# A change to a kernel

A Trainium2 kernel in Tile for eight cores. Each change is traced through the code before it is run; then its result is given, and at the end why.

## The inputs

From the reference program:

~~~python
kernel_name = 'mk_conv_preact_d2_conv_nchw256_746050'
~~~

The reference program's inputs, by name, type and shape, before any split over the cores:

~~~text
x: bfloat16 [8, 256, 128, 128]
L0_conv_Wp: bfloat16 [512, 256]
L0_conv_bp: bfloat16 [512]
L0_conv_Wm: bfloat16 [256, 256]
L0_conv_bm: bfloat16 [256]
L0_conv_alpha: bfloat16 [1]
L0_conv_beta: bfloat16 [1]
L1_conv_w1: bfloat16 [16, 256]
L1_conv_w2: bfloat16 [256, 16]
~~~

## The kernel

This version passes the check below.

~~~python
import numpy as np
from concourse import mybir
import concourse.bass as bass
from concourse.libnrt import get_dma_mask_from_physical, PhysicalAddress, logical_to_physical_core_id
BF = mybir.dt.bfloat16
F32 = mybir.dt.float32
ACTF = mybir.ActivationFunctionType
ALU = mybir.AluOpType
AX = mybir.AxisListType
NARM = 128
def input_shard_spec():
    return {"x": (None, None, ("core_a", "core_b"), "hbm")}
def _phys(arm, rank):
    tgt = arm.logical - arm.logical % 8 + rank
    return logical_to_physical_core_id(tgt, 0 if NARM == 128 else arm.logical // 128, trn_type="TRN2")
def _route(arm, rank):
    dst = logical_to_physical_core_id(arm.logical - arm.logical % 8 + rank, 0, trn_type="TRN2")
    pa = PhysicalAddress.from_phys(dst, node_id=arm.node_id_4)
    return pa, get_dma_mask_from_physical(arm.pa.phys, dst)
def _send(cc, arm, targets, src, sem):
    dsts = []
    for rank, ap in targets:
        pa, mask = _route(arm, rank)
        dsts.append(bass.Dst(ap, rid=pa.rid, pnc=pa.pnc, write_sem=sem.sem if hasattr(sem, "sem") else sem))
    cc.remote_dma_fused([bass.RemoteDMATransfer(dma_engine_mask=mask, src=src, dsts=dsts)])
def kernel(tc, ins, outs):
    from contextlib import ExitStack
    nc = tc.nc
    x, Wp, bp, Wm, bm = (ins[k] for k in ("x", "L0_conv_Wp", "L0_conv_bp", "L0_conv_Wm", "L0_conv_bm"))
    alpha, beta, w1, w2 = (ins[k] for k in ("L0_conv_alpha", "L0_conv_beta", "L1_conv_w1", "L1_conv_w2"))
    out = outs[0]
    NI = 8
    V, A, P, G = nc.vector, nc.scalar, nc.tensor, nc.gpsimd
    groups = [list(range(8))]
    pid = nc.sync.partition_id()
    is0 = nc.sync.snap(pid == 0)
    with ExitStack() as es:
        def pool(name, bufs):
            return es.enter_context(tc.sbuf_pool(name=name, bufs=bufs))
        def ppool(name, bufs):
            return es.enter_context(tc.psum_pool(name=name, bufs=bufs))
        const = pool("const", 1)
        xp = pool("xp", 5)
        ro_p = pool("ro", 2)
        yp_p = pool("yp", 2)
        sq_p = pool("sq", 2)
        bt_p = pool("bt", 7)
        oh_p = pool("oh", 5)
        land_p = pool("land", 3)
        w = pool("w", 2)
        u = pool("u", 1)
        sm = pool("sm", 2)
        ps_sim = ppool("ps_sim", 2)
        ps_bt = ppool("ps_bt", 2)
        ps_mm = ppool("ps_mm", 2)
        ps_ag = ppool("ps_ag", 1)
        ps_s = ppool("ps_s", 1)
        nc.scalar.preload_act_table_set("natural_log_exp_and_others")
        eyeb_np = np.eye(128, dtype=np.float32)
        grp_np = np.kron(np.eye(16), np.ones((8, 8))).astype(np.float32)
        b32_np = np.kron(np.eye(4), np.ones((32, 32))).astype(np.float32)
        cmask_np = np.zeros((128, 2, 2), np.float32)
        for pch in range(128):
            cmask_np[pch, (pch // 32) // 2, (pch // 32) % 2] = 1
        par_np = np.zeros((128, 4), np.float32)
        par_np[0::2, 0] = 1
        par_np[1::2, 1] = 1
        par_np[:, 2:4] = -par_np[:, 0:2]
        ex_np = np.zeros((128, 128), np.float32)
        ex_np[0:16] = grp_np[0:128:8]
        cst = np.concatenate([eyeb_np, grp_np, b32_np, cmask_np.reshape(128, 4), par_np, ex_np], axis=1)
        cst_sb = const.tile([128, 520], F32, name="cst_sb")
        nc.sync.dma_start(out=cst_sb[:], in_=nc.inline_tensor(cst, name="cst_all")[:, :])
        idf = cst_sb[:, 0:128]
        grp = cst_sb[:, 128:256]
        cmask = cst_sb[:, 384:388].rearrange("p (a b) -> p a b", a=2)
        exp16 = cst_sb[0:16, 392:520]
        par = cst_sb[:, 388:392]
        idb = const.tile([128, 128], BF, name="idb")
        V.tensor_copy(out=idb[:], in_=idf)
        b32 = const.tile([128, 128], BF, name="b32")
        V.tensor_copy(out=b32[:], in_=cst_sb[:, 256:384])
        dm = const.tile([128, 2], F32, name="dm")
        dg_np = np.zeros((8, 2), np.float32)
        for r in range(8):
            if r % 2 == r // 4:
                dg_np[r, (r // 2) % 2] = 1
        dgt = nc.inline_tensor(dg_np, name="dgt")
        nc.sync.dma_start(out=dm[:], in_=dgt[bass.ds(pid, 1), :].to_broadcast([128, 2]))
        pv_ = nc.vector.partition_id()
        hb = nc.vector.snap(pv_ % 2)
        hg = nc.gpsimd.snap(nc.gpsimd.partition_id() % 2)
        stg = land_p.tile([128, 7, 1024], BF, name="land")
        wst = stg[:, 0, 0:1024].rearrange("p (g c) -> p g c", g=4)
        nc.scalar.dma_start(out=wst, in_=Wp.rearrange("(g p) c -> p g c", p=128))
        wmst = stg[:, 1, 0:512].rearrange("p (g c) -> p g c", g=2)
        nc.scalar.dma_start(out=wmst, in_=Wm.rearrange("(g p) c -> p g c", p=128))
        w1st = stg[0:16, 2, 0:256]
        nc.scalar.dma_start(out=w1st, in_=w1[:, :])
        w2st = stg[:, 3, 0:32].rearrange("p (g c) -> p g c", g=2)
        nc.scalar.dma_start(out=w2st, in_=w2.rearrange("(g p) c -> p g c", p=128))
        bst = const.tile([128, 2], BF, name="bst")
        nc.scalar.dma_start(out=bst[:], in_=bm.rearrange("(g p) -> p g", p=128))
        bpp_st = const.tile([128, 2], BF, name="bpp_st")
        for fc in range(8):
            nc.scalar.dma_start(out=bpp_st[32 * (fc % 4):32 * (fc % 4) + 32, fc // 4:fc // 4 + 1],
                                in_=bp[64 * fc:64 * fc + 32].rearrange("(p o) -> p o", o=1))
        bpv_st = stg[:, 4, 0:512]
        nc.scalar.dma_start(out=bpv_st, in_=bp.rearrange("(o d) -> o d", o=1).to_broadcast([128, 512]))
        ab_st = const.tile([128, 2], BF, name="ab_st")
        nc.scalar.dma_start(out=ab_st[:, 0:1], in_=alpha.rearrange("(o f) -> o f", o=1).to_broadcast([128, 1]))
        nc.scalar.dma_start(out=ab_st[:, 1:2], in_=beta.rearrange("(o f) -> o f", o=1).to_broadcast([128, 1]))
        bmc = const.tile([128, 2], F32, name="bmc")
        V.tensor_copy(out=bmc[:], in_=bst[:])
        bpp = const.tile([128, 2], F32, name="bpp")
        V.tensor_copy(out=bpp[:], in_=bpp_st[:])
        bpv = const.tile([128, 4, 32], F32, name="bpv")
        bpv5 = bpv_st.rearrange("p (g f t j) -> p g f t j", g=4, f=2, t=2)
        V.tensor_scalar(out=bpv[:], in0=bpv5[:, :, 0, 1, :], scalar1=par[:, 0:1], scalar2=None, op0=ALU.mult)
        V.scalar_tensor_tensor(out=bpv[:], in0=bpv5[:, :, 1, 1, :], scalar=par[:, 1:2], in1=bpv[:], op0=ALU.mult, op1=ALU.add)
        abf = const.tile([128, 2], F32, name="abf")
        V.tensor_copy(out=abf[:], in_=ab_st[:])
        WpT = const.tile([128, 2, 2, 8, 32], BF, name="WpT")
        for g in range(4):
            pt = ps_bt.tile([128, 4, 128], BF, name="bt_ps")
            for a in range(2):
                P.transpose(pt[:, a, :], wst[:, g, 128 * a:128 * a + 128], idb[:])
            for a in range(2):
                for t in range(2):
                    V.tensor_copy(out=WpT[:, a, t, 2 * g:2 * g + 2, :],
                                  in_=pt[:, a, :].rearrange("p (f t j) -> p t f j", f=2, t=2)[:, t])
        WmT = const.tile([128, 2, 256], BF, name="WmT")
        for a in range(2):
            pt = ps_bt.tile([128, 4, 128], BF, name="bt_ps")
            for g in range(2):
                P.transpose(pt[:, g, :], wmst[:, g, 128 * a:128 * a + 128], idb[:])
            V.tensor_copy(out=WmT[:, a, :], in_=pt[:, 0:2, :].rearrange("p g d -> p (g d)"))
        w1T = const.tile([128, 2, 16], F32, name="w1T")
        w2T = const.tile([16, 2, 128], F32, name="w2T")
        pt = ps_bt.tile([128, 4, 128], BF, name="bt_ps")
        for a in range(2):
            P.transpose(pt[:, a, 0:16], w1st[:, 128 * a:128 * a + 128], idb[0:16, 0:16])
            P.transpose(pt[0:16, 2 + a, :], w2st[:, a, :], idb[:])
        V.tensor_copy(out=w1T[:], in_=pt[:, 0:2, 0:16])
        V.tensor_copy(out=w2T[:], in_=pt[0:16, 2:4, :])
        YV, CVS = [], []
        for i in range(5):
            t_ = const.tile([128, 2, 8, 33], BF, name=f"yv{i}")
            G.memset(t_[:, :, :, 32:33], 1.0)
            YV.append(t_)
        for i in range(2):
            t_ = const.tile([128, 4, 33], F32, name=f"cvs{i}")
            G.memset(t_[:, :, 32:33], 1.0)
            CVS.append(t_)
        Tbds = []
        for i in range(2):
            tb = const.tile([128, 4, 2, 32], BF, name=f"tbd{i}")
            G.memset(tb[:], 0.0)
            Tbds.append(tb)
        lnk = const.tile([128, 1], F32, name="lnk")
        V.memset(lnk[:], 10 * float(np.log(2.0)))
        S = {}
        NPIX = 1.0 / (8 * 128 * 128)
        def group_stats(mean, src4, r_):
            V.tensor_scalar(out=mean, in0=src4[:, 0:2], scalar1=NPIX, scalar2=None, op0=ALU.mult)
            t2 = sm.tile([128, 2], F32, name="gs_t2")
            V.scalar_tensor_tensor(out=t2[:], in0=mean, scalar=-1.0, in1=mean, op0=ALU.mult, op1=ALU.mult)
            V.scalar_tensor_tensor(out=t2[:], in0=src4[:, 2:4], scalar=NPIX, in1=t2[:], op0=ALU.mult, op1=ALU.add)
            V.tensor_scalar(out=t2[:], in0=t2[:], scalar1=0.0, scalar2=1e-5, op0=ALU.max, op1=ALU.add)
            A.activation(t2[:], t2[:], ACTF.Ln)
            A.activation(r_, t2[:], ACTF.Exp, scale=-0.5)
        ev = {}
        def at(slot, phase, fn, *args):
            ev.setdefault((slot, phase), []).append((fn, args))
        def load(n):
            d = S[n] = {}
            xt = d["xt"] = xp.tile([128, 2, 2, 1024], BF, name="xt")
            for a in range(2):
                nc.sync.dma_start(out=xt[:, :, a, :], in_=x[n, 128 * a:128 * a + 128].rearrange("p (k h) w -> p k (h w)", k=2))
        def px(n, a, b, ln=512):
            o = b * ln
            return S[n]["xt"][:, o // 1024, a, o % 1024:o % 1024 + ln]
        def p_pool(n, a):
            d = S[n]
            xt = d["xt"]
            if a == 0:
                d["own"] = w.tile([128, 64], F32, name="own")
                d["st1"] = sm.tile([128, 4], F32, name="st1")
            t1 = d["t1", a] = sq_p.tile([128, 4, 256], F32, name="v1a", tag="sq")
            for k in range(2):
                xa = xt[:, k, a, :].rearrange("p (h f) -> p h f", h=2)
                G.tensor_tensor(out=t1[:, 2 * k:2 * k + 2], in0=xa[:, :, 0:256], in1=xa[:, :, 256:512], op=ALU.add)
            G.tensor_tensor(out=t1[:, :, 0:128], in0=t1[:, :, 0:128], in1=t1[:, :, 128:256], op=ALU.add)
            G.tensor_tensor(out=t1[:, :, 0:64], in0=t1[:, :, 0:64], in1=t1[:, :, 64:128], op=ALU.add)
            A.activation(junk[:].rearrange("p (k f) -> p k f", k=2), xt[:, :, a, :], ACTF.Square, accum_out=d["st1"][:, 2 + a:3 + a])
        def p_red(n, a):
            d = S[n]
            V.tensor_reduce(out=d["own"][:, 32 * a:32 * a + 32].rearrange("p (g b) -> p g b", g=4),
                            in_=d.pop(("t1", a))[:, :, 0:64].rearrange("p g (b e) -> p g b e", e=8), axis=AX.X, op=ALU.add)
        def p_stat(n):
            d = S[n]
            own, st = d["own"], d["st1"]
            V.tensor_reduce(out=st[:, 0:2], in_=own[:].rearrange("p (a b) -> p a b", a=2), axis=AX.X, op=ALU.add)
            pss = ps_s.tile([128, 512], F32, name="small")
            P.matmul(pss[0:4, 0:16], lhsT=st[:], rhs=grp[:, 0:128:8], start=True, stop=True)
            pay = d["pay1"] = sm.tile([4, 16], F32, name="pay1")
            V.tensor_copy(out=pay[:], in_=pss[0:4, 0:16])
        def r1(n):
            d = S[n]
            pss = ps_s.tile([128, 512], F32, name="small")
            for R in range(8):
                P.matmul(pss[0:16, 0:4], lhsT=d["every"][:, R, :], rhs=idf[0:4, 0:4], start=(R == 0), stop=(R == 7))
            s4g = d["s4g"] = sm.tile([16, 4], F32, name="s4g")
            V.tensor_copy(out=s4g[:], in_=pss[0:16, 0:4])
            pb = d["pb"] = u.tile([128, 2, 64], BF, name="pb")
            V.tensor_scalar(out=pb[:].rearrange("p a (m s) -> p a m s", m=2), in0=d["pl"][:].rearrange("p m (a s) -> p a m s", a=2), scalar1=1.0 / 64, scalar2=None, op0=ALU.mult)
        def r2(n):
            d = S[n]
            pss = ps_s.tile([128, 512], F32, name="small")
            P.matmul(pss[:, 0:4], lhsT=exp16, rhs=d["s4g"][:], start=True, stop=True)
            s4 = sm.tile([128, 4], F32, name="s4")
            V.tensor_copy(out=s4[:], in_=pss[:, 0:4])
            mean = sm.tile([128, 2], F32, name="mean1")
            rr = d["rr"] = sm.tile([128, 2], F32, name="rr1")
            group_stats(mean[:], s4[:], rr[:])
            mm = d["mm"] = sm.tile([128, 2, 2], BF, name="mm")
            V.tensor_copy(out=mm[:, 0, :], in_=mean[:])
            V.tensor_tensor(out=mm[:, 1, :], in0=mean[:], in1=mm[:, 0, :], op=ALU.subtract)
        def r3(n):
            d = S[n]
            Ws = d["Ws"] = w.tile([128, 2, 512], BF, name="Ws")
            for a in range(2):
                V.tensor_scalar(out=Ws[:, a, :], in0=WpT[:, a].rearrange("p t f j -> p (t f j)"), scalar1=d["rr"][:, a:a + 1], scalar2=None, op0=ALU.mult)
        def r4(n):
            d = S[n]
            Ws, mm, pb = d["Ws"], d["mm"], d["pb"]
            psb = ps_s.tile([128, 512], F32, name="small")
            for g in range(2):
                for a in range(2):
                    P.matmul(psb[:, 2 * g:2 * g + 2], lhsT=Ws[:, a, 128 * g:128 * g + 128], rhs=mm[:, :, a], start=(a == 0 and g == 0), stop=(a == 1), skip_group_check=True)
            for h in range(2):
                for a in range(2):
                    P.matmul(psb[:, 256:512], lhsT=mm[:, h, a:a + 1].to_broadcast([128, 128]), rhs=Ws[:, a, 256:512], start=False, stop=(h == 1 and a == 1), skip_group_check=True)
            bpc = d["bpc"] = sm.tile([128, 2], F32, name="bpc")
            pb2 = psb[:, 0:4].rearrange("p (g h) -> p g h", g=2)
            V.tensor_tensor(out=bpc[:], in0=bpp[:], in1=pb2[:, :, 0], op=ALU.subtract)
            V.tensor_tensor(out=bpc[:], in0=bpc[:], in1=pb2[:, :, 1], op=ALU.subtract)
            bsel = d["bsel"] = w.tile([128, 4, 32], F32, name="bsel")
            pv = psb[:, 256:512].rearrange("p (g f j) -> p g f j", g=4, f=2)
            V.scalar_tensor_tensor(out=bsel[:], in0=pv[:, :, 0, :], scalar=par[:, 2:3], in1=bpv[:], op0=ALU.mult, op1=ALU.add)
            V.scalar_tensor_tensor(out=bsel[:], in0=pv[:, :, 1, :], scalar=par[:, 3:4], in1=bsel[:], op0=ALU.mult, op1=ALU.add)
        def r5(n):
            d = S[n]
            Ws, bpc, pb = d["Ws"], d["bpc"], d["pb"]
            psc = ps_s.tile([128, 512], F32, name="small")
            for g in range(2):
                for a in range(2):
                    P.matmul(psc[:, 64 * g:64 * g + 64], lhsT=Ws[:, a, 128 * g:128 * g + 128], rhs=pb[:, a],
                             start=(a == 0 and g == 0), stop=(a == 1), skip_group_check=True)
            cp = d["cp"] = u.tile([128, 128], F32, name="cp")
            csq = d["csq"] = u.tile([128, 128], BF, name="csq")
            for g in range(2):
                A.activation(cp[:, 64 * g:64 * g + 64], psc[:, 64 * g:64 * g + 64], ACTF.Identity, bias=bpc[:, g:g + 1])
                A.activation(csq[:, 64 * g:64 * g + 64], psc[:, 64 * g:64 * g + 64], ACTF.Square, bias=bpc[:, g:g + 1])
            pbd = d["pbd"] = u.tile([128, 2, 64, 2], BF, name="pbd")
            V.tensor_copy(out=pbd[:], in_=pb[:].rearrange("p a (s o) -> p a s o", o=1).to_broadcast([128, 2, 64, 2]))
        def r6(n):
            d = S[n]
            psn = ps_s.tile([128, 512], F32, name="small")
            P.matmul(psn[:, 0:128], lhsT=b32[:], rhs=d["csq"][:], start=True, stop=True)
            cn = d["cn"] = u.tile([128, 128], F32, name="cn")
            V.tensor_scalar(out=cn[:], in0=psn[:, 0:128], scalar1=1e-24, scalar2=float(2.0 ** 20), op0=ALU.max, op1=ALU.mult)
            A.activation(cn[:], cn[:], ACTF.Ln)
            A.activation(cn[:], cn[:], ACTF.Exp, scale=-0.5, bias=lnk[:])
        def r7(n):
            d = S[n]
            cn, cp = d["cn"], d["cp"]
            V.scalar_tensor_tensor(out=cn[:], in0=cn[:], scalar=abf[:, 0:1], in1=cp[:], op0=ALU.mult, op1=ALU.mult)
            cbd = d["cbd"] = w.tile([128, 2, 2, 64, 2], BF, name="cbd")
            for m in range(2):
                for fp in range(2):
                    A.activation(cbd[:, :, m, :, fp], cn[:].rearrange("p (g s) -> p g s", g=2), ACTF.Copy, scale=cmask[:, m, fp:fp + 1])
        def r8(n):
            d = S[n]
            pbd, Ws = d["pbd"], d["Ws"]
            psv = ps_s.tile([128, 512], F32, name="small")
            for a in range(2):
                P.matmul(psv[:, 0:256], lhsT=pbd[:, a].rearrange("p s o -> p (s o)"), rhs=Ws[:, a, 256:512], start=(a == 0), stop=(a == 1))
            cvs = d["cvs"] = CVS[n % 2]
            pv4 = psv[:, 0:256].rearrange("p (g f j) -> p g f j", g=4, f=2)
            A.activation(cvs[:, :, 0:32], pv4[:, :, 0, :], ACTF.Copy, scale=par[:, 0:1])
            V.scalar_tensor_tensor(out=cvs[:, :, 0:32], in0=pv4[:, :, 1, :], scalar=par[:, 1:2], in1=cvs[:, :, 0:32], op0=ALU.mult, op1=ALU.add)
        def yconv(n, b, g):
            d = S[n]
            if b % 2 == 0 and g == 0:
                d["yp", b // 2] = yp_p.tile([128, 2, 1024], BF, name="yp")
            if g == 0:
                d["ysq", b] = sq_p.tile([128, 2, 512], BF, name="ysq")
            yp, ysq = d["yp", b // 2], d["ysq", b]
            pm = ps_mm.tile([128, 512], F32, name="mm")
            for a in range(2):
                P.matmul(pm[:], lhsT=d["Ws"][:, a, 128 * g:128 * g + 128], rhs=px(n, a, b), start=(a == 0), stop=(a == 1))
            sl = slice(512 * (b % 2), 512 * (b % 2) + 512)
            A.activation(yp[:, g, sl], pm[:], ACTF.Identity, bias=d["bpc"][:, g:g + 1])
            if g == 0:
                V.tensor_tensor(out=ysq[:, g, :], in0=yp[:, g, sl], in1=yp[:, g, sl], op=ALU.mult)
            else:
                A.activation(ysq[:, g, :], pm[:], ACTF.Square, bias=d["bpc"][:, g:g + 1])
        def norm(n, b):
            d = S[n]
            ysq = d.pop(("ysq", b))
            psq = ps_s.tile([128, 512], F32, name="small")
            for q in range(4):
                for g in range(2):
                    P.matmul(psq[:, 8 * q + 4 * g:8 * q + 4 * g + 4], lhsT=ysq[:, g, 128 * q:128 * q + 128], rhs=b32[:, 0:128:32], start=(q == 0 and g == 0), stop=True, skip_group_check=True)
            inv = d["inv", b] = sm.tile([128, 32], F32, name="inv")
            V.tensor_scalar(out=inv[:], in0=psq[:, 0:32], scalar1=1e-24, scalar2=float(2.0 ** 20), op0=ALU.max, op1=ALU.mult)
            A.activation(inv[:], inv[:], ACTF.Ln)
            A.activation(inv[:], inv[:], ACTF.Exp, scale=-0.5, bias=lnk[:])
        def sim(n, t):
            d = S[n]
            q = t % 8
            pq = d["sim", t] = ps_sim.tile([128, 512], F32, name="sim")
            for g in range(2):
                P.matmul(pq[:, 256 * g:256 * g + 256], lhsT=d["yp", t // 8][:, g, 128 * q:128 * q + 128], rhs=d["cbd"][:, g].rearrange("p a s b -> p (a s b)"),
                         start=(g == 0), stop=True, skip_group_check=True)
        def maxeq(n, t):
            d = S[n]
            pq = d.pop(("sim", t))
            if t % 4 == 0:
                d["mx", t // 4] = sm.tile([128, 32], F32, name="mx")
            if t % 2 == 0:
                d["oh", t // 2] = oh_p.tile([128, 2, 512], BF, name="oh")
            mx, oh = d["mx", t // 4], d["oh", t // 2]
            j = 8 * (t % 4)
            V.tensor_reduce(out=mx[:, j:j + 8].rearrange("p (g f) -> p g f", f=2), in_=pq[:].rearrange("p (g s f) -> p g f s", g=4, f=2), axis=AX.X, op=ALU.max)
            mxb = mx[:, j:j + 8].rearrange("p (g o f) -> p g o f", g=4, o=1).to_broadcast([128, 4, 64, 2])
            V.tensor_tensor(out=oh[:, t % 2].rearrange("p (g s f) -> p g s f", g=4, f=2), in0=pq[:].rearrange("p (g s f) -> p g s f", g=4, f=2), in1=mxb, op=ALU.is_equal)
        def yval(n, pr):
            d = S[n]
            yv = d["yv", pr] = YV[(8 * n + pr) % 5]
            pm = ps_mm.tile([128, 512], F32, name="mm")
            for qq in range(2):
                for a in range(2):
                    P.matmul(pm[:, 256 * qq:256 * qq + 256], lhsT=px(n, a, 2 * pr + qq, 128), rhs=d["Ws"][:, a, 256:512],
                             start=(qq == 0 and a == 0), stop=(a == 1), skip_group_check=True)
            A.copy(out=yv[:, :, :, 0:32].rearrange("p t f j -> p (t f) j"), in_=pm[:].rearrange("p (f j) -> p f j", j=32))
        def z1(n, b):
            d = S[n]
            z = d["z", b] = sm.tile([128, 32], F32, name="z")
            V.tensor_tensor(out=z[:], in0=d.pop(("mx", b))[:], in1=d.pop(("inv", b))[:], op=ALU.mult)
            V.tensor_scalar(out=z[:], in0=z[:], scalar1=abf[:, 1:2], scalar2=-80.0, op0=ALU.add, op1=ALU.max)
            A.activation(z[:], z[:], ACTF.Exp, scale=-1.0)
        def z2(n, b):
            d = S[n]
            z = d.pop(("z", b))
            mv = d["mv", b] = sm.tile([128, 32], BF, name="mv")
            V.tensor_scalar(out=z[:], in0=z[:], scalar1=1.0, scalar2=None, op0=ALU.add)
            with nc.allow_low_precision("bf16 weights"):
                V.reciprocal(out=mv[:], in_=z[:])
        def mul(n, pr):
            d = S[n]
            mv = d["mv", pr // 2]
            t2 = pr % 2
            E_ = V
            mvb = mv[:, 16 * t2:16 * t2 + 16].rearrange("p (g o f) -> p g o f", g=8, o=1).to_broadcast([128, 8, 64, 2])
            ov = d["oh", pr][:].rearrange("p t (g s f) -> p (t g) s f", g=4, f=2)
            E_.tensor_tensor(out=ov, in0=ov, in1=mvb, op=ALU.mult)
        def scat(n, t):
            d = S[n]
            pr = t // 2
            if t == 0:
                d["pag"] = ps_ag.tile([128, 4, 66], F32, name="pag")
            if t % 2 == 0:
                d["pbt"] = ps_bt.tile([128, 8, 128], BF, name="bt_ps")
            if t % 4 == 0:
                d["BT", t // 4] = bt_p.tile([128, 4, 512], BF, name="BT")
            pag, pbt, oh, yv = d["pag"], d["pbt"], d["oh", pr], d["yv", pr]
            for g in range(4):
                lw = oh[:, t % 2, 128 * g:128 * g + 128]
                P.matmul(pag[:, g, :], lhsT=lw, rhs=yv[:, t % 2, 2 * g:2 * g + 2, :].rearrange("p f j -> p (f j)"),
                         start=(t == 0 and g == 0), stop=(t == 15), skip_group_check=True)
                P.transpose(pbt[:, 2 * g + t % 2, :], lw, idb[:])
            if t % 2 == 1:
                d.pop(("oh", pr)), d.pop(("yv", pr))
                BT = d["BT", t // 4]
                A.copy(out=BT[:, :, 256 * (pr % 2):256 * (pr % 2) + 256], in_=pbt[:].rearrange("p (g t) l -> p g (t l)", g=4))
            if t == 15:
                part = d["part"] = u.tile([128, 4, 33], F32, name="part")
                V.tensor_scalar(out=part[:], in0=pag[:, :, 0:33], scalar1=par[:, 0:1], scalar2=None, op0=ALU.mult)
                V.scalar_tensor_tensor(out=part[:], in0=pag[:, :, 33:66], scalar=par[:, 1:2], in1=part[:], op0=ALU.mult, op1=ALU.add)
        def d1(n):
            d = S[n]
            part, l2, cvs = d["part"], d["l2"], d["cvs"]
            tot = d["tot"] = u.tile([128, 4, 33], F32, name="tot")
            V.tensor_tensor(out=tot[:], in0=part[:], in1=cvs[:], op=ALU.add)
            V.tensor_tensor(out=tot[:], in0=tot[:], in1=l2[:], op=ALU.add)
            rc = sm.tile([128, 4], F32, name="rc")
            V.reciprocal(out=rc[:], in_=tot[:, :, 32])
            V.tensor_tensor(out=tot[:, :, 0:32], in0=tot[:, :, 0:32], in1=rc[:].rearrange("p (g o) -> p g o", o=1).to_broadcast([128, 4, 32]), op=ALU.mult)
            V.tensor_tensor(out=tot[:, :, 0:32], in0=tot[:, :, 0:32], in1=d["bsel"][:], op=ALU.add)
            tb = Tbds[n % 2]
            for f in range(2):
                A.activation(tb[:, :, f, :], tot[:, :, 0:32], ACTF.Copy, scale=par[:, f:f + 1])
        def d3(n):
            d = S[n]
            tb = Tbds[n % 2]
            ptt = ps_bt.tile([128, 8, 128], BF, name="bt_ps")
            for i in range(2):
                P.transpose(ptt[:, i, :], tb[:, 2 * i:2 * i + 2].rearrange("p g f j -> p (g f j)"), idb[:])
            Tt = d["Tt"] = u.tile([128, 2, 128], BF, name="Tt")
            V.tensor_copy(out=Tt[:], in_=ptt[:, 0:2, :])
        def d4(n):
            d = S[n]
            Tt = d["Tt"]
            Gs = d["Gs"] = u.tile([128, 4, 256], BF, name="Gs", tag="gs")
            for gg in range(2):
                sl = slice(64 * gg, 64 * gg + 64)
                pg = ps_mm.tile([128, 512], F32, name="mm")
                for g2 in range(2):
                    P.matmul(pg[:, 256 * g2:256 * g2 + 256], lhsT=Tt[sl, g2, :], rhs=WmT[sl, g2, :], start=(g2 == 0), stop=True, skip_group_check=True)
                A.copy(out=Gs[:, gg::2, :], in_=pg[:].rearrange("p (g d) -> p g d", g=2))
        def dconv(n, c):
            d = S[n]
            Gs = d["Gs"]
            b, a = c // 2, c % 2
            if c == 0:
                d["sa"] = sm.tile([128, 2, 4], F32, name="sa")
                d["st2"] = sm.tile([128, 6], F32, name="st2")
                d["trc"] = sm.tile([128, 2, 2], F32, name="trc")
            xv = px(n, a, b)
            BT = d["BT", b]
            pm = ps_mm.tile([128, 512], F32, name="mm")
            act = True
            for g in range(4):
                P.matmul(pm[:], lhsT=Gs[:, g, 128 * a:128 * a + 128], rhs=BT[:, g, :], start=(g == 0), stop=(g == 3 and not act))
            acc = d["sa"][:, a, b:b + 1]
            if act:
                P.matmul(pm[:], lhsT=idb[:], rhs=xv, start=False, stop=True)
                A.activation(xv, pm[:], ACTF.Identity, bias=bmc[:, a:a + 1], accum_out=acc)
            else:
                V.scalar_tensor_tensor(out=xv, in0=pm[:], scalar=bmc[:, a:a + 1], in1=xv, op0=ALU.add, op1=ALU.add, accum_out=acc)
        def d5(n, a):
            d = S[n]
            xt, st, trc = d["xt"], d["st2"], d["trc"]
            A.activation(junk[:].rearrange("p (k f) -> p k f", k=2), xt[:, :, a, :], ACTF.Square, accum_out=st[:, 2 + a:3 + a])
            base = xt[:, 0, a, :]
            tmp = sm.tile([128, 2, 2], F32, name="dtmp")
            for k in range(2):
                cand = bass.AP(tensor=base.tensor, offset=base.offset + 2048 * k + 16 * k, ap=[base.ap[0], [32, 2], [65, 16]])
                V.tensor_reduce(out=tmp[:, k, :], in_=cand, axis=AX.X, op=ALU.add)
            V.tensor_tensor(out=trc[:, a, :], in0=tmp[:, 0, :], in1=tmp[:, 1, :], op=ALU.add)
        def d6(n):
            d = S[n]
            st, trc = d["st2"], d["trc"]
            V.tensor_reduce(out=st[:, 0:2], in_=d["sa"][:], axis=AX.X, op=ALU.add)
            V.tensor_tensor(out=trc[:], in0=trc[:], in1=dm[:].rearrange("p (o k) -> p o k", o=1).to_broadcast([128, 2, 2]), op=ALU.mult)
            V.tensor_reduce(out=st[:, 4:6], in_=trc[:], axis=AX.X, op=ALU.add)
            pss = ps_s.tile([128, 512], F32, name="small")
            P.matmul(pss[0:6, 0:128], lhsT=st[:], rhs=idf, start=True, stop=True)
            pay = d["pay2"] = u.tile([6, 128], F32, name="pay2")
            V.tensor_copy(out=pay[:], in_=pss[0:6, 0:128])
        def f1(n):
            d = S[n]
            pss = ps_s.tile([128, 512], F32, name="small")
            for R in range(8):
                P.matmul(pss[:, 0:6], lhsT=d["every2"][:, R, :], rhs=idf[0:6, 0:6], start=(R == 0), stop=(R == 7))
            s6 = d["s6"] = sm.tile([128, 6], F32, name="s6")
            V.tensor_copy(out=s6[:], in_=pss[:, 0:6])
        def f2(n):
            d = S[n]
            s6 = d["s6"]
            psg = ps_s.tile([128, 512], F32, name="small")
            P.matmul(psg[:, 0:4], lhsT=grp, rhs=s6[:, 0:4], start=True, stop=True)
            mean = d["mean2"] = sm.tile([128, 2], F32, name="mean2")
            rr = d["rr2"] = sm.tile([128, 2], F32, name="rr2")
            group_stats(mean[:], psg, rr[:])
        def f3(n):
            d = S[n]
            s6, mean, rr = d["s6"], d["mean2"], d["rr2"]
            yc = sm.tile([128, 2], F32, name="yc")
            V.scalar_tensor_tensor(out=yc[:], in0=s6[:, 4:6], scalar=1.0 / 128, in1=mean[:], op0=ALU.mult, op1=ALU.subtract)
            V.tensor_tensor(out=yc[:], in0=yc[:], in1=rr[:], op=ALU.mult)
            psh = ps_s.tile([128, 512], F32, name="small")
            for a in range(2):
                P.matmul(psh[0:16, 0:1], lhsT=w1T[:, a, :], rhs=yc[:, a:a + 1], start=(a == 0), stop=(a == 1))
            h = d["h"] = sm.tile([16, 1], F32, name="h")
            V.tensor_scalar(out=h[:], in0=psh[0:16, 0:1], scalar1=0.0, scalar2=None, op0=ALU.max)
        def f4(n):
            d = S[n]
            psz = ps_s.tile([128, 512], F32, name="small")
            for a in range(2):
                P.matmul(psz[:, a:a + 1], lhsT=w2T[:, a, :], rhs=d["h"][:], start=(a == 0), stop=True, skip_group_check=True)
            sg = d["sg"] = sm.tile([128, 2], F32, name="sg")
            V.tensor_scalar(out=sg[:], in0=psz[:, 0:2], scalar1=-1.0, scalar2=80.0, op0=ALU.mult, op1=ALU.min)
            A.activation(sg[:], sg[:], ACTF.Exp)
        def f5(n):
            d = S[n]
            xt, sg, rr, mean = d["xt"], d["sg"], d["rr2"], d["mean2"]
            V.tensor_scalar(out=sg[:], in0=sg[:], scalar1=1.0, scalar2=None, op0=ALU.add)
            V.reciprocal(out=sg[:], in_=sg[:])
            V.tensor_tensor(out=sg[:], in0=sg[:], in1=rr[:], op=ALU.mult)
            Ac = sm.tile([128, 2], F32, name="Ac")
            V.tensor_scalar(out=Ac[:], in0=sg[:], scalar1=1.0, scalar2=None, op0=ALU.add)
            Bc = sm.tile([128, 2], F32, name="Bc")
            V.scalar_tensor_tensor(out=Bc[:], in0=sg[:], scalar=-1.0, in1=mean[:], op0=ALU.mult, op1=ALU.mult)
            sx = d["sx"] = u.tile([128, 2, 1024], BF, name="sx")
            ro = d["ro"] = ro_p.tile([128, 2, 16, 128], BF, name="ro")
            xm = xt[:].rearrange("p k a f -> p (k a f)")
            for a in range(2):
                V.tensor_scalar(out=sx[:, a, :], in0=xm[:, bass.ds(2048 * (1 - hb) + 1024 * a, 1024)], scalar1=Ac[:, a:a + 1], scalar2=Bc[:, a:a + 1], op0=ALU.mult, op1=ALU.add)
            for a in range(2):
                E_ = V if n == NI - 1 else G
                hq = hb if n == NI - 1 else hg
                E_.tensor_scalar(out=ro[:, a, :, bass.ds(64 * hq, 64)], in0=xm[:, bass.ds(2048 * hq + 1024 * a, 1024)].rearrange("p (r c) -> p r c", c=64), scalar1=Ac[:, a:a + 1], scalar2=Bc[:, a:a + 1], op0=ALU.mult, op1=ALU.add)
        def f6(n):
            d = S[n]
            E_, hq = (V, hb) if n == NI - 1 else (G, hg)
            E_.tensor_copy(out=d["ro"][:].rearrange("p a r c -> p (a r) c")[:, :, bass.ds(64 * (1 - hq), 64)], in_=d["rx"][:].rearrange("p a (r c) -> p (a r) c", c=64))
        blk = {}
        def enter(B):
            outs_, bid = [], 0
            its = sorted(comms[B])
            for kind, n, j in its:
                d = S[n]
                if kind == "E1":
                    d["every"] = u.tile([4, 8, 16], F32, name="every1")
                    d["pl"] = u.tile([128, 2, 64], F32, name="pl")
                    outs_ += [d["every"][:], d["pl"][:]]
                elif kind == "E2":
                    d["l2"] = u.tile([128, 4, 33], F32, name="l2")
                    outs_.append(d["l2"][:])
                elif kind == "E3":
                    d["every2"] = u.tile([6, 8, 128], F32, name="every2")
                    outs_.append(d["every2"][:])
                elif kind == "E5":
                    d["rx"] = u.tile([128, 2, 1024], BF, name="rx")
                    outs_.append(d["rx"][:])
                else:
                    d["land", j] = land_p.tile([128, 7, 1024], BF, name="land")
                    outs_.append(d["land", j][:])
            ns = len(its) + sum(k == "E1" for k, _, _ in its)
            cm = tc.collective(replica_groups=groups, shared_outs=outs_, sems=ns, stream="s%d" % (B // 4 % 2), alternate_barrier_sems=True)
            blk[B] = (cm, cm.__enter__(), its)
        def body(B):
            cm, cc, its = blk.pop(B)
            si = iter(cc.sems)
            sems = {it: [next(si) for _ in range(2 if it[0] == "E1" else 1)] for it in its}
            for it in its:
                kind, n, j = it
                if kind in ("E1", "E3"):
                    d = S[n]
                    ev_, pay = (d["every"], d["pay1"]) if kind == "E1" else (d["every2"], d["pay2"])
                    inc = cc.remote_dma_broadcast_einops(ev_[:], pay[:], remote_sem=sems[it][0], repeat="R p f -> S p R f")
                    cc.wait_inc(sems[it][0], inc, acquire=[ev_[:]])
            p2p = [it for it in its if it[0] != "E3"]
            if p2p:
                for arm in tc.SwitchCoreId([mybir.EngineType.Pool], n=NARM):
                    r = arm.logical % 8
                    sent = False
                    for it in p2p:
                        kind, n, j = it
                        d = S[n]
                        sem = sems[it][-1]
                        if kind == "E1":
                            m = (r // 2) % 2
                            G.tensor_copy(out=d["pl"][:, m, :], in_=d["own"][:])
                            _send(cc, arm, [(r ^ 2, d["pl"][:, m, :])], d["own"][:], sem)
                            sent = True
                        elif kind == "E2":
                            _send(cc, arm, [(r ^ 2, d["l2"][:])], d["part"][:], sem)
                            sent = True
                        elif kind == "E5":
                            _send(cc, arm, [(r ^ 1, d["rx"][:])], d["sx"][:], sem)
                            sent = True
                        elif r != 0:
                            src = d["ro"][:, j // 2].rearrange("p r c -> p (r c)")[:, 1024 * (j % 2):1024 * (j % 2) + 1024]
                            _send(cc, arm, [(0, d["land", j][:, r - 1, :])], src, sem)
                            sent = True
                    if not sent:
                        cc.wait_entry_barrier(synchronizes=[S[n]["land", j][:] for k, n, j in p2p])
                    if r == 0:
                        for it in p2p:
                            if it[0] == "E4":
                                cc.wait_inc(sems[it][0], 80, acquire=[S[it[1]]["land", it[2]][:]])
            for it in p2p:
                d = S[it[1]]
                if it[0] != "E4":
                    cc.wait_inc(sems[it][-1], 16, acquire=[d[{"E1": "pl", "E2": "l2", "E5": "rx"}[it[0]]][:]])
            cm.__exit__(None, None, None)
        def store(n, j):
            d = S[n]
            a, h = j // 2, j % 2
            o = out[n, 128 * a:128 * a + 128].rearrange("p (r h f) w -> p r h (f w)", r=8, h=2)
            nc.sync.dma_start(out=o[:, 0, h, :], in_=d["ro"][:, a].rearrange("p r c -> p (r c)")[:, 1024 * h:1024 * h + 1024], cond=is0)
            for r in range(1, 8):
                nc.sync.dma_start(out=o[:, r, h, :], in_=d["land", j][:, r - 1, :], cond=is0)
            if j == 3:
                S.pop(n)
        junk = const.tile([128, 2048], BF, name="junk")
        comms = {}
        def comm(B, *it):
            comms.setdefault(B, []).append(it)
        for n in range(NI):
            T = 16 * n
            at(T - 28 if n >= 2 else -30 + n, 9, load, n)
            for a in range(2):
                at(T - 26 + 2 * a, 3, p_pool, n, a)
                at(T - 24 + 2 * a, 0, p_red, n, a)
            at(T - 22, 0, p_stat, n)
            comm(T - 18, "E1", n, 0)
            for s_, r_ in zip((-14, -12, -11, -9, -8, -7, -5, -4), (r1, r2, r3, r4, r5, r6, r7, r8)):
                at(T + s_, 7, r_, n)
            for c in range(8):
                at(T - 6 + 2 * c, 3, yconv, n, c // 2, c % 2)
            for b, s_ in enumerate((-1, 3, 7, 11)):
                at(T + s_, 4, norm, n, b)
            for t in range(16):
                at(T + t - 1, 1, sim, n, t)
                at(T + t, 2, maxeq, n, t)
                at(T + 5 + t, 6, scat, n, t)
            for pr in range(8):
                at(T + 2 * pr + 2, 5, yval, n, pr)
                at(T + 4 * (pr // 2) + 4 + pr % 2, 5, mul, n, pr)
            for b in range(4):
                at(T + 4 * b + 3, 5, z1, n, b)
                at(T + 4 * b + 4, 0, z2, n, b)
            comm(T + 22, "E2", n, 0)
            at(T + 25, 0, d1, n)
            at(T + 26, 7, d3, n)
            at(T + 27, 7, d4, n)
            for c in range(8):
                at(T + 28 + c, 3, dconv, n, c)
            at(T + 35, 8, d5, n, 0)
            at(T + 36, 8, d5, n, 1)
            at(T + 37, 8, d6, n)
            comm(T + 42, "E3", n, 0)
            at(T + 45, 7, f1, n)
            at(T + 46, 0, f2, n)
            at(T + 46, 7, f3, n)
            at(T + 47, 0, f4, n)
            at(T + 47, 7, f5, n)
            comm(T + 50, "E5", n, 0)
            at(T + 53, 7, f6, n)
            for j in range(4):
                comm(T + 54 + 4 * j, "E4", n, j)
                at(T + 57 + 4 * j, 9, store, n, j)
        for B in comms:
            at(B - 2, 9, enter, B)
            at(B, 9, body, B)
        with tc.manual_schedule(engines={mybir.EngineType.Pool, mybir.EngineType.SP}):
            for key in sorted(ev):
                for fn, args in ev[key]:
                    fn(*args)
~~~

## The check

Each version is built for the chip and then run in the instruction-level simulator with its race detector on. The run must end, and the outputs must be finite and agree with the reference within bounds. A version can fail by a data race, a semaphore race, a deadlock, NaN or inf, wrong values, a read of memory that it has not written, or a refusal by the build. The simulator fills memory that was never written with NaN and refuses most reads of bytes that still belong to an earlier tile. Tile gives a tile its slot at its first write; tiles of one tag take their slots in the order in which the code first writes them, while other ready work may be reordered; a deadlock over slots is found when the kernel is built. The race detector takes semaphore waits and drains, with what follows from them, as order. Queue order serves between TensorE's matmuls and transposes, except in the row-tile case below; on another engine it does not order a compute instruction's write after an earlier compute instruction's read, whatever the distance. It also counts as data races, when nothing orders them, two engines on one PSUM bank and 32-partition quadrant, reads included; two matmuls from different row tiles of one tiling mode into one bank and quadrant; and two Pool instructions in which different Q7 cores both read or both write the same 16 partitions, the cores being counted from each operand's start partition. A wait on an engine's compute instruction covers its earlier compute instructions. Most reads of SBUF or PSUM bytes last written under another tensor's name are refused, padding included.

## Change 1, to the kernel above

~~~diff
--- before.py
+++ after.py
@@ -648,7 +648,7 @@
         for B in comms:
             at(B - 2, 9, enter, B)
             at(B, 9, body, B)
-        with tc.manual_schedule(engines={mybir.EngineType.Pool, mybir.EngineType.SP}):
+        with tc.manual_schedule():
             for key in sorted(ev):
                 for fn, args in ev[key]:
                     fn(*args)
~~~

### Trace

1. The diff has one hunk. `tc.manual_schedule(engines={mybir.EngineType.Pool, mybir.EngineType.SP})` becomes `tc.manual_schedule()`. It alters no tile, shape, PSUM bank, semaphore or index, only the set of engines whose instructions stay in the order the code writes them. The default of `engines` is not printed. With the restriction dropped, the natural reading is that PE, ACT and DVE keep code order too.

2. What code order means here: `for key in sorted(ev)` calls the functions by (slot, phase). Data dependences always point backwards in that order, so they cannot form a cycle by themselves. Slots can. A tile's first write waits for a free slot of its tag, and a slot's release waits for all of its tile's accessors. If an accessor comes later in code on the same engine, strict order blocks it. So each tag needs its lifetime counted with T = 16n.

3. `xp`, 5 slots: `load` at T-28 phase 9, last read in `f5` at T+47 phase 7. Load of n+5 falls at T+52. It fits.

4. `yp`, 2 slots: first half written at T-6, read by `sim` until T+6, and reused at T+10. Second half T+2 to T+14, reused at T+18. `ysq`: b=0 lives from T-6.3 to T-1.4, b=2 begins at T+2.3; b=1 ends at T+3.4, b=3 begins at T+6.3. Both fit.

5. `oh`, 5 slots: T+2pr to T+2pr+6, reused five pairs later at T+2pr+10. `BT`, 7 slots: i=0 written at T+6.6, read by `dconv` until T+29.3; seven later is n+1, i=3 at T+34.6. `land`, 3 slots: entered at T+52+4j, stored at T+57+4j, reused 12 slots after entry. `ro`: T+47 to T+69, reused at T+79. No cycle in these.

6. PSUM: `pag`, one slot, is used from T+5.6 to T+20.6, and the next image begins at T+21.6. `sim` tiles last from T+t-1 to T+t with two slots. Each `small` tile is consumed inside its own function. These close.

7. `w`, 2 slots per tag. `own`: T-24 to the E1 body at T-18. `Ws`: `r3` at T-11, last `yval` at T+16.5; n+2 writes at T+21.7. `cbd`: `r7` at T-5, last `sim` at T+14; n+2 at T+27. These three fit.

8. `bsel` in the same pool: `bsel = d["bsel"] = w.tile([128, 4, 32], F32, name="bsel")` is written in `r4`. The offsets `(-14, -12, -11, -9, ...)` put `r4` at T-9 phase 7. Its last reader is `d1` at T+25 phase 0: `V.tensor_tensor(out=tot[:, :, 0:32], in0=tot[:, :, 0:32], in1=d["bsel"][:], op=ALU.add)`. Does `r4` of n+2 come after that? It stands at T+32-9 = T+23 phase 7, before T+25.

9. With real numbers: `bsel` of n=0 is written at slot -9 and n=1 at slot 7, filling both slots. `r4(2)` is issued at slot 23 phase 7; its `V.scalar_tensor_tensor(out=bsel[:], in0=pv[:, :, 0, :], ...)` needs the slot of n=0. The release needs `d1(0)` at slot 25, also on `V`. In DVE code order, `r4(2)` stands ahead of `d1(0)`, so DVE waits for an instruction queued behind itself.

10. Was this reachable before? DVE was then free: `d1(0)` needs `part`, `cvs`, `l2`, and `l2` comes from the E2 body at slot 22, none of which needs `r4(2)`. The scheduler could issue `d1(0)` first while the write of `bsel` waited for a slot. That explains why two slots sufficed. `tot` and `Tbds` add no dependence on `r4(2)`.

11. Other tags: `bpc` lives T-9 to T+8 and is reused at T+23; `CVS[n % 2]` is rewritten at T+28 after T+25. Neither closes a cycle.

12. Weighing: data hazards remain covered by the tracked dependences, so no race or wrong value follows. The `bsel` cycle is present for n=0 on any schedule that keeps DVE in code order, and a slot deadlock is found when the kernel is built. The forecast is a deadlock; the residual doubt is the unprinted default of `engines`.

Verdict before the run: it deadlocks (chance of passing: 6 in 100).

### Result

The version deadlocked.

~~~text
concourse.bass_interp.DeadlockException: Deadlock detected!
Tile xt_4073 (needed by I-4074, InstDMACopy from kernel.py::179) is waiting for a slot of tag 'xt' (without tag= or offset=, a tile's tag is its name) of pool 'xp' (bufs=5); all of that tag's slots are held by xt_1054, xt_1845, xt_256, xt_259, xt_2861.
Tile bsel_2079 (needed by I-2080, InstTensorScalarPtr from kernel.py::250) is waiting for a slot of tag 'bsel' (without tag= or offset=, a tile's tag is its name) of pool 'w' (bufs=2); all of that tag's slots are held by bsel_1155, bsel_601.
Tile small_2120 (needed by I-2121, InstMatmult from kernel.py::258) is waiting for a slot of tag 'small' (without tag= or offset=, a tile's tag is its name) of pool 'ps_s' (bufs=1); all of that tag's slots are held by small_2067.
If the tiles on a line above must be live at the same time, raise bufs= for their tag or give some of them another tag.
Core 0, ins I-2081, InstTensorScalarPtr from kernel.py::251 deadlocked waiting for instruction I-2080, InstTensorScalarPtr from kernel.py::250 to complete in instruction I-2081
Core 0, ins I-2083, InstTensorScalarPtr from kernel.py::358 deadlocked waiting for instruction I-2081, InstTensorScalarPtr from kernel.py::251 to start in instruction I-2083
Core 0, ins I-2084, InstReciprocal from kernel.py::360 deadlocked waiting for instruction I-2083, InstTensorScalarPtr from kernel.py::358 to complete in instruction I-2084
Core 0, ins I-2085, InstTensorReduce from kernel.py::198 deadlocked waiting for instruction I-2084, InstReciprocal from kernel.py::360 to start in instruction I-2085
Core 0, ins I-2091, InstTensorReduce from kernel.py::336 deadlocked waiting for instruction I-2085, InstTensorReduce from kernel.py::198 to start in instruction I-2091
Core 0, ins I-2092, InstTensorTensor from kernel.py::338 deadlocked waiting for instruction I-2091, InstTensorReduce from kernel.py::336 to complete in instruction I-2092
[cut]
~~~

## Trying a fix

Steps 8 and 9 hold. The message's bsel_2079 waits while bsel_601 and bsel_1155 fill tag 'bsel' of pool 'w'; I-2080 blocks the DVE queue. A repair can put d1(n) before r4(n+2) in code order; moving d1 costs no SBUF, unlike a third slot.

~~~diff
--- before.py
+++ after.py
@@ -627,5 +627,5 @@
                 at(T + 4 * b + 4, 0, z2, n, b)
             comm(T + 22, "E2", n, 0)
-            at(T + 25, 0, d1, n)
+            at(T + 23, 0, d1, n)
             at(T + 26, 7, d3, n)
             at(T + 27, 7, d4, n)
~~~

`d1(n)` moves to (T+23, 0), after the E2 body at (T+22, 9) and before `r4` of n+2 at (T+23, 7). `part`, `cvs` and `bsel` are all written earlier in code. DVE may wait longer for `l2`, but the peers' sends need nothing behind it. A recount of the other tags, PSUM included, finds no second slot cycle. The remaining risk is a collective or scheduling effect of fully ordered engines that the first deadlock hid. Chance of passing: 86 in 100.

The patched version passed the check.

The run confirms the reordering under `tc.manual_schedule()`; no second slot cycle appeared, though the patched version was not run on a chip. The patch cures the fault and keeps the change whole. It gives up two slots of distance between the E2 body and `d1`, in which other DVE work was issued ahead of the wait for `l2`. At slot T+23 only the phases, 0 against 7, keep `d1(n)` ahead of `r4(n+2)`.

## Why change 1 failed

A tile's first write waits until a slot of its tag is free, and with `tc.manual_schedule()` the DVE instructions also keep the order in which the code issues them; the message's "waiting for ... to start" lines show that chain. Here `r4(2)` waits for a slot of `bsel` that only `d1(0)`, behind it on DVE, can free. The line `w = pool("w", 2)` stands in the passing kernel too. There only Pool and SP were held to code order, so `d1(0)` could be issued before the blocked write.

On a chip. The build stops while the instructions are being ordered, so no program exists and nothing reaches a chip.

The trace in hindsight. The forecast was right, and steps 8 and 9 decided it.

Step 3 holds too: the load of image n+5 falls at T+52, after `f5` at T+47, so the `xt` line names no cycle of its own. The `small` wait is likely a consequence as well, since the blocked `r4` has not finished reading its PSUM tile.

Step 1 rested on the unprinted default of `engines`; the waits among DVE instructions in the message settle that DVE is held to code order. The patched version passes with that order kept.

To carry over. When a change holds more engines to code order, compare for each tag the last use of a tile, read or write, with the first write of the tile `bufs` later. If that write comes earlier in code on the same engine while all of the tag's other slots stay held, the build deadlocks. With the other slots held in the same way, it does so on different engines too, if the last use needs, directly or through other engines, an instruction queued behind that write.
